# A change to a kernel

A Trainium2 kernel in raw Bass. Each change is traced through the code before it is run; then its result is given, and at the end why.

## The inputs

From the reference program:

~~~python
kernel_name = 'mk_vit_tower_postln_d1_tok_img768_r4_c46509'
~~~

The reference program's inputs, by name, type and shape:

~~~text
x: float32 [64, 3, 96, 96]
L0_tok_ln_gamma: float32 [3840]
L0_tok_ln_beta: float32 [3840]
L0_tok_W: float32 [192, 3840]
L0_tok_b: float32 [192]
L0_attn_Wq: float32 [192, 192]
L0_attn_bq: float32 [192]
L0_attn_Wk: float32 [192, 192]
L0_attn_bk: float32 [192]
L0_attn_Wv: float32 [192, 192]
L0_attn_bv: float32 [192]
L0_attn_rel_table: float32 [255, 192]
L0_attn_Wpk: float32 [192, 192]
L0_attn_bpk: float32 [192]
L0_attn_Wpq: float32 [192, 192]
L0_attn_bpq: float32 [192]
L0_attn_Wo: float32 [192, 192]
L0_attn_bo: float32 [192]
L0_ffn_g1: float32 [192]
L0_ffn_b1: float32 [192]
L0_ffn_g2: float32 [192]
L0_ffn_b2: float32 [192]
L0_ffn_Wr: float32 [192]
L0_ffn_br: float32 []
L0_ffn_Wq: float32 [192, 192]
L0_ffn_bq: float32 [192]
L0_ffn_Wk: float32 [192, 192]
L0_ffn_bk: float32 [192]
L0_ffn_Wv: float32 [192, 192]
L0_ffn_bv: float32 [192]
L0_ffn_Wo: float32 [192, 192]
L0_ffn_bo: float32 [192]
L0_ffn_Wm: float32 [192, 192]
L0_ffn_bm: float32 [192]
L0_ffn_W1: float32 [192, 768]
L0_ffn_bf1: float32 [768]
L0_ffn_W2: float32 [768, 192]
L0_ffn_bf2: float32 [192]
~~~

## The kernel

This version passes the check below. Parts that the changes do not touch are left out, as marked.

~~~python
from contextlib import ExitStack
import concourse.bass as bass
from concourse import mybir
F32 = mybir.dt.float32
ALU = mybir.AluOpType
ACT = mybir.ActivationFunctionType
AX = mybir.AxisListType
P = 128
B = 64
GRID = 6
T = GRID * GRID
D = 192
HALF = D // 2
H = 12
DH = D // H
FF = 4 * D
CH = 3
PATCH = 16
PDIM = PATCH * PATCH * 5 * CH
EPS = 1e-5
NT = B * T // P
TPR = NT // GRID
TOK = B * T
CHUNK = TPR * P
REL = 2 * T - 1
WIN = T + 1
NB = 12
NQ = NB // 2 + 1
ROW = CH * NQ * B
QW = NQ * B
GQ = 3
NR = 4
H3 = 3
GW = H3 * DH
OROWS = 64 + GW
HT_COLS = H * T
PAIRS = B // 2
NSEL = 5
SLOT = NSEL + 1
BIAS_ROWS = ["tok_b", "bv1", "bo1", "b1", "bm", "bo2", "bf2"]
COLS = ["bq1", "bk1", "bpk", "bpq", "bq2", "bk2", "g1", "b1", "g2", "b2", "bv2"]
WCH = 24
NMIX = 9
WRAW = WCH + 6
def build(nc, x, wtok, gam, bet, watt, wout, relt, wffn, w2, brow, col, bf1, br, cst, lower, out):
    with ExitStack() as ctx:
        def sb(name, shape):
            return ctx.enter_context(nc.sbuf_tensor(name, shape, F32))
        def sem(name):
            return ctx.enter_context(nc.semaphore(name))
# ... lines 51 to 59 left out
        bias = sb("bias", [P, len(BIAS_ROWS), D])
        cs = sb("cs", [P, 2 * P + 6 + 2 + 2 + 1 + T])
        colb = sb("colb", [HALF, 2 * len(COLS)])
        bf1s = sb("bf1s", [P, FF // P])
        brs = sb("brs", [P, 1])
        st = sb("st", [P, 128])
        ident = cs[:, 0:P]
        ident2 = cs[:, P:2 * P]
        hmask = cs[0:HALF, 2 * P:2 * P + 6]
        emask = cs[0:HALF, 2 * P + 6:2 * P + 8]
        sidem = cs[:, 2 * P + 8:2 * P + 10]
        imgc = cs[:, 2 * P + 10:2 * P + 11]
        rowc = cs[:, 2 * P + 11:2 * P + 11 + T]
        def brow_bc(name):
            return bias[:, BIAS_ROWS.index(name), :]
        def fcol(name, m):
            k = 2 * COLS.index(name) + m
            return colb[:, k:k + 1]
# ... lines 78 to 120 left out
        FFC = 5 * D + 1 + FF
# ... lines 122 to 170 left out
        idx = ctx.enter_context(nc.sbuf_tensor("idx", [P, 4], mybir.dt.uint32))
# ... lines 172 to 175 left out
        bank = ctx.enter_context(nc.psum_tensor("bank", [P, 8, 512], F32))
        vd = nc.dram_tensor("v_scratch", [TOK, D], F32, kind="Internal").ap()
        v2d = nc.dram_tensor("v2_scratch", [TOK, D], F32, kind="Internal").ap()
        nd = nc.dram_tensor("normed_scratch", [TOK, D], F32, kind="Internal").ap()
        sd = nc.dram_tensor("chosen_scratch", [TOK, D], F32, kind="Internal").ap()
        cd = nc.dram_tensor("c_scratch", [B, T, HT_COLS], F32, kind="Internal").ap()
# ... lines 182 to 238 left out
        s_inv = sem("probs_inv")
        s_nrm = sem("probs_ready")
        pt_ps = sem("probsT_ps")
        pt_sb = sem("probsT_ready")
# ... lines 243 to 315 left out
        XCH = [(0, 1), (1, 3), (3, 5), (5, 7), (7, 9), (9, 11), (11, 12)]
        xv = xs
        def window(i):
            return [(a, 2 * i - 1 + a) for a in range(4) if 0 <= 2 * i - 1 + a < NB]
        def load_x(eng, k):
            r0, r1 = XCH[k]
            for h in range(2):
                eng.dma_start(xs[64 * h:64 * h + 64, r0:r1, :, 1 - h:NQ - h, :],
                              x[64 * h:64 * h + 64, r0:r1, :, :, :]).then_inc(s_x[k], 16)
# ... lines 325 to 328 left out
            def load_w(k):
                sp.dma_start(wraw[:, 6 * k:6 * k + 6, :], wtok[:, 6 * k:6 * k + 6, :]).then_inc(s_w[k], 16)
# ... lines 331 to 339 left out
            sp.dma_start(wos[:, :, :], wout).then_inc(s_wat, 16)
            sp.wait_ge(rsq_ready, NB)
            sp.dma_start(relts, relt).then_inc(s_rel, 16)
            for ip in range(T // 2):
                sp.wait_ge(c_ready, 2 * ip + 2)
                sp.dma_start(cd[:, 2 * ip:2 * ip + 2, :],
                             ax[0:B, 2 * ip * HT_COLS:(2 * ip + 2) * HT_COLS].rearrange("p (i c) -> p i c", i=2)
                             ).then_inc(c_out, 16)
            sp.wait_ge(c_out, 16 * (T // 2))
            sp.wait_ge(ring_zero, 1)
            for k in range(2):
                sp.dma_start(sd.rearrange("(k n p) o -> k p n o", k=2, p=P)[k],
                             ann[:, 0:9 * D].rearrange("p (n o) -> p n o", o=D)).then_inc(zero_out, 16)
            sp.wait_ge(zero_out, 32)
            def load_c(g):
                if g >= 2:
                    sp.wait_ge(s_sum, 2 * g - 2)
                for ib in range(2):
                    sp.dma_start(cring[64 * ib:64 * ib + T, g % 2, :, :],
                                 cd[4 * g + ib:4 * g + ib + 3:2, :, :].rearrange("n i c -> i n c")
                                 ).then_inc(c_in[g % 2], 16)
            def load_v(g):
                if g >= 2:
                    sp.wait_ge(o_ps, 2 * g - 2)
                if g == 0:
                    sp.wait_ge(pad_zero, 1)
                for r in range(H3):
                    sp.dma_start(vbd[T * r:T * r + T, g % 2, :, :].rearrange("p n (k c) -> p (n k) c", c=GW)[:, :, r * DH:(r + 1) * DH],
                                 vd.rearrange("(t b) (k c) -> t (b k) c", b=B, c=GW)[:, 16 * g:16 * g + 16, r * DH:(r + 1) * DH]
                                 ).then_inc(v_in[g % 2], 16)
            load_c(0)
            for g in range(PAIRS // 2):
                if g + 1 < PAIRS // 2:
                    load_c(g + 1)
                if g == 0:
                    for k in range(3):
                        sp.wait_ge(vz_out[k], 32)
                load_v(g)
            sp.wait_ge(s_ps, PAIRS)
            sp.dma_start(wf, wffn).then_inc(s_wf, 16)
            sp.dma_start(w2s, w2).then_inc(s_wf, 16)
            sp.dma_start(lows, lower.partition_broadcast(P)).then_inc(s_low, 16)
            for i in range(GRID):
                sp.wait_ge(n_ready, TPR * (i + 1))
                sp.dma_start(nd[i * CHUNK:(i + 1) * CHUNK, :].rearrange("(n p) o -> p n o", p=P),
                             norm[:, TPR * i:TPR * i + TPR, :]).then_inc(nd_out, 16)
                sp.wait_ge(v2_ready, TPR * (i + 1))
                sp.dma_start(v2d[i * CHUNK:(i + 1) * CHUNK, :].rearrange("(n p) o -> p n o", p=P),
                             v2s[:, TPR * i:TPR * i + TPR, 0:D]).then_inc(v2_out, 16)
            sp.wait_ge(v2_out, 16 * GRID)
            sp.wait_ge(vj_zero, 1)
            for ib in range(2):
                sp.dma_start(vj[64 * ib:64 * ib + T, :, :],
                             v2d.rearrange("(t n e) o -> e t n o", t=T, e=2)[ib]).then_inc(vj_in, 16)
            def load_chosen(i):
                if i >= 4:
                    sp.wait_ge(h2_ready, TPR * (i - 3))
                sp.dma_start(scr[:, TPR * (i % 4):TPR * (i % 4) + TPR, :],
                             sd[i * CHUNK:(i + 1) * CHUNK, :].rearrange("(n p) o -> p n o", p=P)).then_inc(sc_in[i % 4], 16)
            sp.wait_ge(sc_out, 48)
            for i in range(4):
                load_chosen(i)
            for n in range(NT):
                if n in (0, TPR):
                    load_chosen(4 + n // TPR)
                sp.wait_ge(y_out, n + 1)
                sp.dma_start(out[:, 2 * n:2 * n + 2, :].rearrange("b t o -> t b o"), nat[:, n, :]).then_inc(s_out, 16)
            sp.wait_ge(s_out, 16 * NT)
        @block.tensor
        def _(pe):
            def tok_product(n, a, r, first, last):
                k = 0
                for s in range(2):
                    for c in range(CH):
                        q0 = 2 * (n % TPR) + s
                        pe.matmul(bank[:, n % (2 * TPR), 0:D + 1], xs[:, r, c, q0:q0 + 2, :], wg[:, a, s, c, :],
                                  start=(first and k == 0), stop=(last and k == 2 * CH - 1))
                        k += 1
            def tok_squares(i):
                pe.wait_ge(ss_ready, i + 1)
                for n in range(TPR * i, TPR * i + TPR):
                    pe.matmul(bank[:, n % (2 * TPR), D + 8:D + 9], ssum[:, i % 2, n % TPR * P:n % TPR * P + P], ones[:, 0:1],
                              start=True, stop=True).then_inc(tok_ps, 1)
            def tok_row(i):
                rows = window(i)
                for k in range(7):
                    if XCH[k][0] <= rows[-1][1] < XCH[k][1]:
                        pe.wait_ge(s_x[k], 32)
                if i == 0:
                    for a, r in rows:
                        pe.wait_ge(s_x[(r + 1) // 2], 32)
                        pe.wait_ge(wg_ready, {1: 4, 2: 6, 3: 7}[a])
                        for n in range(TPR):
                            tok_product(n, a, r, a == 1, a == 3)
                else:
                    pe.wait_ge(wg_ready, 8)
                    for n in range(TPR * i, TPR * i + TPR):
                        if n >= 2 * TPR:
                            pe.wait_ge(h_ready, n - 2 * TPR + 1)
                        for a, r in rows:
                            tok_product(n, a, r, (a, r) == rows[0], (a, r) == rows[-1])
                        if n == TPR + 1:
                            pe.wait_ge(red_ready, 2)
                            for k in range(2):
                                mm = pe.matmul(bank[:, 6, k * D:(k + 1) * D], ones[:, :], red[:, k, :], start=True, stop=True)
                            mm.then_inc(swcb_ps, 1)
                tok_squares(i)
            def h_turn(n):
                pe.wait_ge(h_ready, n + 1)
                if n >= 2:
                    pe.wait_ge(ht_ready, n - 1)
                for m in range(2):
                    mm = pe.transpose(bank[0:HALF, 6 + n % 2, m * P:(m + 1) * P],
                                      nat[:, n, m * HALF:(m + 1) * HALF], ident)
                mm.then_inc(htr_ps, 1)
            pe.wait_ge(ones_set, 1)
            pe.wait_ge(pads_left, 1)
            pe.wait_ge(pads_right, 1)
            for i in range(GRID):
                tok_row(i)
                if i == 1:
                    pe.wait_ge(s_cst, 16)
                    pe.wait_ge(swb_ready, 2)
                if i:
                    for n in range(TPR * (i - 1), TPR * i):
                        h_turn(n)
            for jj in range(TPR):
                h_turn(TPR * (GRID - 1) + jj)
            pe.wait_ge(s_wat, 32)
            pe.wait_ge(s_rel, 16)
            pe.wait_ge(h_ready, NT)
            for v in range(2):
                for m in range(2):
                    for kk in range(2):
                        mm = pe.matmul(bank[0:HALF, 0, (2 * v + m) * REL:(2 * v + m + 1) * REL],
                                       wat[:, 3 + v, kk, m * HALF:(m + 1) * HALF], relts[:, v, kk, :],
                                       start=(kk == 0), stop=(kk == 1))
            mm.then_inc(pk_ps, 1)
            pe.wait_ge(pk_sb, 1)
            for i in range(GRID):
                pe.wait_ge(ht_ready, TPR * (i + 1))
                for which in range(2):
                    for m in range(2):
                        u = 4 * i + 2 * which + m
                        if u >= 6:
                            o = u - 6
                            if o % 4 < 2:
                                pe.wait_ge(q_ready, 2 * (o // 4) + o % 4 + 1)
                            else:
                                pe.wait_ge(k_ready, 2 * (2 * (o // 4) + o % 4 - 2) + 2)
                        for kk in range(2):
                            mm = pe.matmul(bank[0:HALF, u % 6, 0:CHUNK], wat[:, which, kk, m * HALF:(m + 1) * HALF],
                                           ht[:, kk, i * CHUNK:(i + 1) * CHUNK], start=(kk == 0), stop=(kk == 1))
                        mm.then_inc(qk_ps, 1)
            pe.wait_ge(q_ready, 2 * GRID)
            pe.wait_ge(k_ready, 4 * GRID)
            pe.wait_ge(bd_ready, 4)
            for jp in range(T // 2):
                if jp >= 4:
                    pe.wait_ge(p2c_act, jp - 3)
                    pe.wait_ge(p2c_dve, jp - 3)
                dst = bank[:, jp % 4, 0:H * WIN].rearrange("p (g m e w) -> p g m e w", g=GQ, m=2, e=2)
                for m in range(2):
                    for e in range(2):
                        mm = pe.matmul(dst[:, :, m, e, :],
                                       ke[:, m, e, 2 * jp:2 * jp + 2, :].rearrange("p t b -> p (t b)"),
                                       bdt[:, 1, m, e:6:2, T - 2 - 2 * jp:T - 2 - 2 * jp + WIN],
                                       start=True, stop=True)
                mm.then_inc(p2c_ps, 1)
            for ip in range(T // 2):
                u = ip + T // 2
                if ip < 4:
                    pe.wait_ge(p2c_act, u - 3)
                    pe.wait_ge(p2c_dve, u - 3)
                else:
                    pe.wait_ge(c_ready, 2 * (ip - 3))
                dst = bank[:, u % 4, 0:H * WIN].rearrange("p (g m e w) -> p g m e w", g=GQ, m=2, e=2)
                for m in range(2):
                    mm = pe.matmul(dst[:, :, m, :, :],
                                   qt[:, m, 2 * ip:2 * ip + 2, :].rearrange("p t b -> p (t b)"),
                                   bdt[:, 0, m, :, T - 2 - 2 * ip:T - 2 - 2 * ip + WIN].rearrange("p (g e) w -> p g e w", e=2),
                                   start=True, stop=True)
                mm.then_inc(c2p_ps, 1)
            for n in range(NT):
                if n >= 2:
                    pe.wait_ge(vz_ready, n - 1)
                for kk in range(2):
                    mm = pe.matmul(bank[:, 6 + n % 2, 0:D], ht[:, kk, n * P:(n + 1) * P], wat[:, 2, kk, :],
                                   start=(kk == 0), stop=(kk == 1))
                mm.then_inc(v_ps, 1)
            def scores(n):
                if n >= 2:
                    pe.wait_ge(s_sum, n - 1)
                for m in range(2):
                    for ib in range(2):
                        for g in range(GQ):
                            mm = pe.matmul(bank[64 * ib:64 * ib + T, GQ * (n % 2) + g, m * 2 * T:(m + 1) * 2 * T],
                                           qt[32 * g:32 * g + 32, m, :, 2 * n + ib],
                                           ke[32 * g:32 * g + 32, m, :, :, 2 * n + ib], start=True, stop=True)
                mm.then_inc(s_ps, 1)
            def turn(n):
                pe.wait_ge(s_nrm, n + 1)
                if n:
                    pe.wait_ge(pt_sb, n)
                for k in range(4):
                    mm = pe.transpose(bank[0:H3 * T, 6, k * P:(k + 1) * P],
                                      sring[:, n % NR, k * H3 * T:(k + 1) * H3 * T], ident)
                mm.then_inc(pt_ps, 1)
            def blend(n):
                pe.wait_ge(pt_sb, n + 1)
                pe.wait_ge(v_in[n // 2 % 2], 48 * (n // 4 + 1))
                if n:
                    pe.wait_ge(o_sb, n)
                for ib in range(2):
                    for k in range(4):
                        r0, m = 64 * (k % 2), k // 2
                        mm = pe.matmul(bank[r0:r0 + GW, 7, (2 * m + ib) * T:(2 * m + ib + 1) * T],
                                       vbd[:, n // 2 % 2, 2 * (n % 2) + ib, k * GW:(k + 1) * GW],
                                       ptr[:, n % 2, k, 64 * ib:64 * ib + T], start=True, stop=True)
                mm.then_inc(o_ps, 1)
            def keep_clock(products):
                for _ in range(products):
                    pe.matmul(bank[:, 6, 0:2 * P], ident, cs[:, 0:2 * P], start=True, stop=True)
            pe.wait_ge(vz_ready, NT)
            keep_clock(8)
            pe.wait_ge(sbank_zero, 2)
            pe.wait_ge(c_ready, T)
            for n in range(PAIRS + 4):
                if n < PAIRS:
                    scores(n)
                if n < 3:
                    keep_clock((2, 5, 5)[n])
                if n == 3:
                    pe.wait_ge(pad_zero, 2)
                if 0 <= n - 3 < PAIRS:
                    turn(n - 3)
                if n >= 4:
                    blend(n - 4)
            def wo(i):
                for n in range(TPR * i, TPR * i + TPR):
                    if n >= 2:
                        pe.wait_ge(r_ready, n - 1)
                    for m in range(2):
                        mm = pe.matmul(bank[:, n % 2, 0:D], ot[:, m, 2 * n:2 * n + 2, :].rearrange("p t b -> p (t b)"),
                                       wos[:, m, :], start=(m == 0), stop=(m == 1))
                    mm.then_inc(wo_ps, 1)
            def n_turn(i):
                if i >= 2:
                    pe.wait_ge(nt_ready, 2 * (i - 1))
                for n in range(TPR * i, TPR * i + TPR):
                    pe.wait_ge(n_ready, n + 1)
                    for m in range(2):
                        mm = pe.transpose(bank[0:HALF, 4 + 2 * (i % 2) + m, n % TPR * P:n % TPR * P + P],
                                          norm[:, n, m * HALF:(m + 1) * HALF], ident)
                mm.then_inc(n_ps, 1)
            def v2_row(i):
                pe.wait_ge(nt_ready, 2 * (i + 1))
                for n in range(TPR * i, TPR * i + TPR):
                    if n >= 2:
                        pe.wait_ge(v2_ready, n - 1)
                    for kk in range(2):
                        mm = pe.matmul(bank[:, 2 + n % 2, 0:D + 1], nt_[:, kk, n * P:(n + 1) * P], wf[:, kk, WV:WV + D + 1],
                                       start=(kk == 0), stop=(kk == 1))
                    mm.then_inc(v2_ps, 1)
            pe.wait_ge(o_sb, PAIRS)
            for i in range(GRID + 3):
                if i < GRID:
                    wo(i)
                if 2 <= i < GRID + 2:
                    n_turn(i - 2)
                if i >= 3:
                    if i == 3:
                        pe.wait_ge(s_wf, 32)
                    v2_row(i - 3)
            for i in range(GRID):
                if i == 1:
                    pe.wait_ge(zz_ready, 1)
                    pe.matmul(bank[:, 6, 0:T], ident2, zz[:, :, :].rearrange("p e n -> p (e n)"),
                              start=True, stop=True).then_inc(z_ps, 1)
                for m in range(2):
                    u = 2 * i + m
                    if u >= 2:
                        pe.wait_ge(k2_ready, u - 1)
                    else:
                        pe.wait_ge(r_ready, NT)
                    for kk in range(2):
                        mm = pe.matmul(bank[0:HALF, u % 2, 0:CHUNK], wf[:, kk, WK + m * HALF:WK + (m + 1) * HALF],
                                       nt_[:, kk, i * CHUNK:(i + 1) * CHUNK], start=(kk == 0), stop=(kk == 1))
                    mm.then_inc(k2_ps, 1)
            def mix(n):
                if n == NMIX:
                    pe.wait_ge(pm_ready, 1)
                    pe.wait_ge(as_ready, 3)
                if n >= 2:
                    pe.wait_ge(x2_ready, n - 1)
                else:
                    pe.wait_ge(v2_ready, NT)
                for kk in range(2):
                    mm = pe.matmul(bank[:, 2 + n % 2, 0:D], nt_[:, kk, n * P:(n + 1) * P], wf[:, kk, WM:WM + D],
                                   start=(kk == 0), stop=(kk == 1))
                mm.then_inc(x2_ps, 1)
            for n in range(NMIX):
                mix(n)
            pe.wait_ge(oh_ready, 2)
            for m in range(2):
                pe.matmul(bank[0:HALF, 4 + m, SLOT * B:(SLOT + 1) * B], brow_bc("b1")[:, m * HALF:(m + 1) * HALF], wdiag,
                          start=True, stop=True)
            for m in range(2):
                for n in range(NT):
                    mm = pe.matmul(bank[0:HALF, 4 + m, NSEL * B:SLOT * B], norm[:, n, m * HALF:(m + 1) * HALF], pwd[:, n, :],
                                   start=(n == 0), stop=(n == NT - 1))
            pe.wait_ge(g_in, 48)
            for k in range(3):
                rows = P if k < 2 else B
                for m in range(2):
                    mm = pe.transpose(bank[0:HALF, 4 + m, k * P:k * P + rows], gsb[0:rows, k, m * HALF:(m + 1) * HALF],
                                      ident[0:rows, 0:rows])
            mm.then_inc(gt_ps, 1)
            pe.wait_ge(z_exp, 1)
            pe.wait_ge(g_ready, 2)
            for m in range(2):
                for kk in range(2):
                    mm = pe.matmul(bank[0:HALF, 6 + m, 0:NSEL * B], wf[:, kk, WQ + m * HALF:WQ + (m + 1) * HALF],
                                   gt[:, kk, 0:NSEL, :].rearrange("p s b -> p (s b)"), start=(kk == 0), stop=(kk == 1))
                mm.then_inc(q2_ps, 1)
            pe.wait_ge(x2_ready, NMIX)
            pe.wait_ge(pg_ready, 1)
            for kk in range(2):
                mm = pe.matmul(bank[:, 3, 0:D], gt[:, kk, NSEL:NSEL + 2, :].rearrange("p s b -> p (s b)"),
                               wf[:, kk, WM:WM + D], start=(kk == 0), stop=(kk == 1))
            mm.then_inc(pm_ps, 1)
            pe.wait_ge(qe_ready, 7)
            pe.wait_ge(k2_ready, 2 * GRID)
            for n in range(PAIRS):
                for ib in range(2):
                    for m in range(2):
                        q0 = 32 * (2 * ib + m)
                        mm = pe.matmul(bank[q0:q0 + 32, n // 12, n % 12 * T:n % 12 * T + T], qe[:, m, 2 * n + ib, :],
                                       kt[:, m, :, 2 * n + ib], start=True, stop=True)
                if n % 12 == 11 or n == PAIRS - 1:
                    mm.then_inc(l2_ps, 1)
            def turn2(k):
                pe.wait_ge(l2_ready, 2 * (k // 3 + 1))
                if k >= 2:
                    pe.wait_ge(t2_ready, k - 1)
                for n in range(4):
                    mm = pe.transpose(bank[0:W2X, 4 + k % 2, n * P:(n + 1) * P], s2x[:, 4 * k + n, :], ident)
                mm.then_inc(t2_ps, 1)
            def context(k):
                pe.wait_ge(t2_ready, k + 1)
                if k >= 2:
                    pe.wait_ge(c2_ready, 2 * (k - 1))
                for n in range(4):
                    for m in range(2):
                        c0 = (8 * m + 2 * n) * 32
                        mm = pe.matmul(bank[0:HALF, 6 + k % 2, c0:c0 + 64].rearrange("p (e c) -> p e c", e=2),
                                       vj[:, 4 * k + n, m * HALF:(m + 1) * HALF],
                                       pt2[:, k % 2, n, :].rearrange("p (e m c) -> p e m c", e=2, m=2)[:, :, m, :],
                                       start=True, stop=True)
                mm.then_inc(c2_ps, 1)
            pe.wait_ge(vj_in, 32)
            pe.wait_ge(q2_sb, 2)
            for k in range(PAIRS // 4 + 1):
                if k < PAIRS // 4:
                    turn2(k)
                if k:
                    context(k - 1)
            pe.wait_ge(ctx_ready, 2)
            pe.wait_ge(pm_ready, 1)
            for k in range(3):
                rows = P if k < 2 else B
                for m in range(2):
                    mm = pe.matmul(bank[0:rows, 3 + k, 0:D], o2t[:, m, :, :].rearrange("p s b -> p (s b)")[:, k * P:k * P + rows],
                                   wf[:, m, WO:WO + D], start=(m == 0), stop=(m == 1))
                mm.then_inc(as_ps, 1)
            for n in range(NMIX, NT):
                mix(n)
            def n2_turn(i):
                if i:
                    pe.wait_ge(n2t_ready, 2 * i)
                for n in range(TPR * i, TPR * i + TPR):
                    pe.wait_ge(n2_ready, n + 1)
                    for m in range(2):
                        mm = pe.transpose(bank[0:HALF, 2 + m, n % TPR * P:n % TPR * P + P],
                                          mrg[:, 2 + i % 2, n % TPR, m * HALF:(m + 1) * HALF], ident)
                mm.then_inc(n2_ps, 1)
            def ffn1(i):
                pe.wait_ge(n2t_ready, 2 * (i + 1))
                for k in range(FF // P):
                    u = 6 * i + k
                    if u >= 2:
                        pe.wait_ge(f1_ready, u - 1)
                    for kk in range(2):
                        mm = pe.matmul(bank[:, 4 + u % 2, 0:CHUNK], wf[:, kk, W1 + k * P:W1 + (k + 1) * P],
                                       nt_[:, kk, i * CHUNK:(i + 1) * CHUNK], start=(kk == 0), stop=(kk == 1))
                    mm.then_inc(f1_ps, 1)
            def ffn2(n):
                i, j = n // TPR, n % TPR
                pe.wait_ge(f1_ready, 6 * (i + 1))
                if n >= 2:
                    pe.wait_ge(y_ready, n - 1)
                for k in range(FF // P):
                    mm = pe.matmul(bank[:, 6 + n % 2, 0:D], hid[:, i % 3, k, j * P:(j + 1) * P], w2s[:, k, :],
                                   start=(k == 0), stop=(k == FF // P - 1))
                mm.then_inc(f2_ps, 1)
            for i in range(1, GRID + 2):
                if 1 <= i <= GRID:
                    n2_turn(i - 1)
                if i >= 2:
                    for n in range(TPR * (i - 2), TPR * (i - 1)):
                        ffn2(n)
                if 1 <= i <= GRID:
                    ffn1(i - 1)
        @block.vector
        def _(dve):
            dve.memset(xs[0:64, :, :, 0, :].rearrange("p r c b -> p (r c) b"), 0.0).then_inc(pads_left, 1)
            dve.memset(wgf[:, :, D:D + 1], 1.0).then_inc(wc_ready, 1)
            dve.wait_ge(wc_ready, 1)
            dve.memset(wg[0:64, 1:3, 1, :, D:D + 1], 2.0).then_inc(wg_ready, 1)
            dve.memset(wg[64:128, 1:3, 0, :, D:D + 1], 2.0).then_inc(wg_ready, 1)
            dve.wait_ge(s_gb, 32)
            def gained(k):
                dve.wait_ge(s_w[k], 16)
                scale = gams[:, 6 * k:6 * k + 6].unsqueeze(2).to_broadcast([P, 6, D])
                dst = wgf[:, 6 * k:6 * k + 6, 0:D] if k < 4 else wgc.rearrange("p a c o -> p (a c) o")
                return dve.tensor_tensor(dst, wraw[:, 6 * k:6 * k + 6, :], scale, ALU.mult)
            def centre_in(a):
                s0, s1 = wg[64:128, 1 + a, 0, :, 0:D], wg[0:64, 1 + a, 1, :, 0:D]
                dve.tensor_tensor(s0, s0, wgc[64:128, a, :, :], ALU.add).then_inc(wg_ready, 1)
                dve.tensor_tensor(s1, s1, wgc[0:64, a, :, :], ALU.add).then_inc(wg_ready, 1)
            gained(1).then_inc(wc_ready, 1)
            gained(4).then_inc(wc_ready, 1)
# ... lines 772 to 778 left out
            def channel_sum(r):
                dve.wait_ge(sq_ready, r + 1)
                dve.tensor_reduce(rsq[:, r % 6, :], sq[:, r % 2, :, :].rearrange("p c q -> p q c"), AX.X,
                                  ALU.add).then_inc(rsq_ready, 1)
            def window_squares(i):
                dve.wait_ge(eu_ready, i + 1)
                if i >= 2:
                    dve.wait_ge(tok_ps, TPR * (i - 1))
                dve.scalar_tensor_tensor(side1, esum[i % 2], sidem[:, 1:2], usum[i % 2], ALU.mult, ALU.add).then_inc(ss_part, 1)
                dve.scalar_tensor_tensor(esum[i % 2], esum[i % 2], sidem[:, 0:1], usum[i % 2], ALU.mult,
                                         ALU.add).then_inc(ss_part, 1)
                dve.wait_ge(ss_part, 2 * i + 2)
                dve.tensor_tensor(ssum[:, i % 2, :], side1[:, 0:CHUNK], esum[i % 2][:, B:B + CHUNK], ALU.add).then_inc(ss_ready, 1)
# ... lines 792 to 862 left out
            def win(u, par, flip):
                w = bank[64 * par:64 * par + 64, u % 4, 0:H * WIN].rearrange("p (h w) -> p h w", w=WIN)
                return w[:, :, 1 - par:1 - par + T]
# ... lines 866 to 888 left out
            def v3(t):
                return t.rearrange("p (h j) -> p h j", j=T)
            def total(n):
                dve.wait_ge(s_exp, n + 1)
                dve.tensor_reduce(rs[0:100, n % NR, :], v3(sring[0:100, n % NR, :]), AX.X, ALU.add).then_inc(s_tot, 1)
                dve.wait_ge(s_tot, n + 1)
                dve.reciprocal(rs[0:100, n % NR, :], rs[0:100, n % NR, :]).then_inc(s_inv, 1)
# ... lines 896 to 900 left out
                def by_group(t):
                    return t.rearrange("p g (m c) -> p g m c", m=2)
# ... lines 903 to 912 left out
            def step(ins):
                steps[0] += 1
                ins.then_inc(dve_step, 1)
            def settle():
                dve.wait_ge(dve_step, steps[0])
            def moments(k, i, src):
                for j in range(TPR):
                    step(dve.bn_stats(stats[:, j, :], src[:, TPR * i + j, :]))
                settle()
                for j in range(TPR):
                    step(dve.bn_aggr(lnb[:, k, TPR * i + j, 0:2], stats[:, j, :]))
                settle()
            def lnv(k, i, c):
                return lnb[:, k, TPR * i:TPR * i + TPR, c]
            def centre(k, dst, src, n, c=2):
                return dve.tensor_scalar(dst, src, lnb[:, k, n, 0:1], lnb[:, k, n, c:c + 1], ALU.subtract, ALU.mult)
            def resid(i):
                for n in range(TPR * i, TPR * i + TPR):
                    dve.wait_ge(wo_ps, n + 1)
                    dve.wait_ge(hb_ready, n + 1)
                    dve.tensor_tensor(nat[:, n, :], bank[:, n % 2, 0:D], nat[:, n, :], ALU.add).then_inc(r_ready, 1)
                dve.wait_ge(r_ready, TPR * (i + 1))
                moments(0, i, nat)
                dve.tensor_scalar(lnv(0, i, 2), lnv(0, i, 1), EPS, None, ALU.add).then_inc(ln_var, 1)
                dve.tensor_scalar(lnv(0, i, 3), lnv(0, i, 1), 1.0 + EPS, EPS * EPS, ALU.mult, ALU.add).then_inc(ln_var, 1)
            def n_norm(i):
                dve.wait_ge(ln_rstd, i + 1)
                for n in range(TPR * i, TPR * i + TPR):
                    centre(0, norm[:, n, :], nat[:, n, :], n, 3).then_inc(n_ready, 1)
                dve.scalar_tensor_tensor(nb1[:, TPR * i:TPR * i + TPR], lnv(0, i, 0), -1.0, lnv(0, i, 2), ALU.mult,
                                         ALU.mult).then_inc(nb_ready, 1)
# ... lines 944 to 1071 left out
            def n2_norm(i):
                dve.wait_ge(ln2_rstd, i + 1)
                if i >= 2:
                    dve.wait_ge(n2_ps, i - 1)
                for n in range(TPR * i, TPR * i + TPR):
                    centre(1, mrg[:, 2 + i % 2, n % TPR, :], norm[:, n, :], n).then_inc(n2_ready, 1)
            def final(i):
                for n in range(TPR * i, TPR * i + TPR):
                    dve.wait_ge(f2_ps, n + 1)
                    dve.wait_ge(res_ready, n + 1)
                    dve.tensor_tensor(nat[:, n, :], bank[:, 6 + n % 2, 0:D], nat[:, n, :], ALU.add).then_inc(y_ready, 1)
                dve.wait_ge(y_ready, TPR * (i + 1))
                moments(2, i, nat)
                dve.tensor_scalar(lnv(2, i, 2), lnv(2, i, 1), EPS, None, ALU.add).then_inc(ln3_var, 1)
            def out_norm(i):
                dve.wait_ge(ln3_rstd, i + 1)
                for n in range(TPR * i, TPR * i + TPR):
                    centre(2, nat[:, n, :], nat[:, n, :], n).then_inc(y_out, 1)
# ... lines 1090 to 1097 left out
        def _(act):
            for k in range(2):
                load_x(act, k)
            act.dma_start(cs[:, :], cst).then_inc(s_cst, 16)
            act.wait_ge(pads_left, 1)
            act.wait_ge(pads_right, 1)
            def squares(r):
                act.wait_ge(s_x[(r + 1) // 2], 32)
                if r >= 2:
                    act.wait_ge(rsq_ready, r - 1)
                act.activation(sq[:, r % 2, :, :].rearrange("p c q -> p (c q)"),
                               xs[:, r, :, :, :].rearrange("p c q b -> p (c q b)"), ACT.Square).then_inc(sq_ready, 1)
# ... lines 1110 to 1134 left out
            def pt_copy(n):
                act.wait_ge(pt_ps, n + 1)
                if n >= 2:
                    act.wait_ge(o_ps, n - 1)
                act.copy(ptr[0:H3 * T, n % 2, :, :], bank[0:H3 * T, 6, :].rearrange("p (k c) -> p k c", k=4)[:, :, 0:100]).then_inc(pt_sb, 1)
            def o_copy(n):
                act.wait_ge(o_ps, n + 1)
                act.copy(ot[:, :, :, 2 * n:2 * n + 2].rearrange("p m t b -> p m b t"),
                         bank[0:OROWS, 7, 0:4 * T].rearrange("p (m b t) -> p m b t", m=2, b=2)).then_inc(o_sb, 1)
# ... lines 1144 to 1154 left out
            def router_exp():
                act.wait_ge(z_ps, 1)
                act.wait_ge(nbr_ready, 1)
                act.activation(rt[:, :], bank[:, 6, 0:T], ACT.Exp, scale=-1.0, bias=nbr[:, :]).then_inc(z_exp, 1)
            def turned(i, ps_ready, sb_ready, b, gain, shift):
                act.wait_ge(ps_ready, i + 1)
                for m in range(2):
                    act.activation(nt_[:, m, i * CHUNK:(i + 1) * CHUNK], bank[0:HALF, b + m, 0:CHUNK], ACT.Identity,
                                   scale=fcol(gain, m), bias=fcol(shift, m)).then_inc(sb_ready, 1)
# ... lines 1164 to 1179 left out
            def mix_out(n):
                act.wait_ge(x2_ps, n + 1)
                act.copy(mixed[:, n, :], bank[:, 2 + n % 2, 0:D]).then_inc(x2_ready, 1)
# ... lines 1183 to 1207 left out
        def _(pool):
            def rstd_tok(i):
                pool.wait_ge(tvar, i + 1)
                pool.tensor_tensor(rst[:, :], st[:, 3 * TPR:4 * TPR], nhalf[:, 0:TPR], ALU.pow).then_inc(trstd, 1)
# ... lines 1212 to 1217 left out
            def beta_w():
                pool.wait_ge(wg_ready, 8)
                pool.wait_ge(wc_ready, 4)
                pool.wait_ge(s_gb, 32)
                pool.tensor_tensor(wraw, wraw, bets[:, :].unsqueeze(2).to_broadcast([P, WRAW, D]), ALU.mult).then_inc(wb_ready, 1)
# ... lines 1223 to 1243 left out
            for n in range(PAIRS + 1):
# ... lines 1245 to 1249 left out
                if n:
# ... lines 1251 to 1253 left out
                    pool.tensor_tensor(sv, sv, rs[0:100, k % NR, :].unsqueeze(2).to_broadcast([100, H, T]),
                                       ALU.mult).then_inc(s_nrm, 1)
            def rstd(k, i, var_ready, rstd_ready):
                pool.wait_ge(var_ready, i + 1)
                pool.tensor_tensor(lnb[:, k, TPR * i:TPR * i + TPR, 2], lnb[:, k, TPR * i:TPR * i + TPR, 2], nhalf[:, 0:TPR],
                                   ALU.pow).then_inc(rstd_ready, 1)
# ... lines 1260 to 1275 left out
            def shift_mix(n):
                pool.wait_ge(x2_ready, n + 1)
                pool.tensor_tensor(mixed[:, n, :], mixed[:, n, :], brow_bc("bm"), ALU.add).then_inc(mb_ready, 1)
# ... lines 1279 to 1287 left out
            def residual(n):
                pool.wait_ge(h2_ready, n + 1)
                pool.tensor_tensor(nat[:, n, :], nat[:, n, :], norm[:, n, :], ALU.add).then_inc(res_part, 1)
                pool.wait_ge(res_part, n + 1)
                pool.tensor_tensor(nat[:, n, :], nat[:, n, :], brow_bc("bf2"), ALU.add).then_inc(res_ready, 1)
# ... lines 1293 to 1300 left out
def kernel(**a):
# ... lines 1302 to 1320 left out
    def split(w):
        return w.reshape(2, HALF, -1).transpose(1, 0, 2)
    A, F = "L0_attn_", "L0_ffn_"
# ... lines 1324 to 1361 left out
    for name, v in arrays.items():
        feed[f"in_{name}"] = np.ascontiguousarray(v)
        args.append(nc.dram_tensor(f"in_{name}", feed[f"in_{name}"].shape, F32, kind="ExternalInput").ap())
    args.append(nc.dram_tensor("out_0", (B, T, D), F32, kind="ExternalOutput").ap())
# ... lines 1366 to 1369 left out
~~~

## The check

Each version is built for the chip and then run in the instruction-level simulator with its race detector on. The run must end, and the outputs must be finite and agree with the reference within bounds. A version can fail by a data race, a semaphore race, a deadlock, NaN or inf, wrong values, a read of memory that it has not written, or a refusal by the build. The simulator fills memory that was never written with NaN and refuses most reads of bytes that still belong to an earlier tile.

## Change 1, to the kernel above

~~~diff
--- before.py
+++ after.py
@@ -568,7 +568,9 @@
                 if n < PAIRS:
                     scores(n)
                 if n < 3:
-                    keep_clock((2, 5, 5)[n])
+                    keep_clock((4, 8, 8)[n])
+                elif n < PAIRS:
+                    keep_clock(3)
                 if n == 3:
                     pe.wait_ge(pad_zero, 2)
                 if 0 <= n - 3 < PAIRS:
~~~

### Trace

1. The single hunk sits in the tensor engine's attention loop `for n in range(PAIRS + 4)`, with PAIRS = 32.
   - For n = 0, 1, 2 the counts rise from 2, 5, 5 to 4, 8, 8.
   - For n = 3..31 a new `keep_clock(3)` runs between `scores(n)` and `turn(n - 3)`.
   - Each product writes `bank[:, 6, 0:2 * P]`, that is bank 6, columns 0..255, all 128 partitions. It reads `ident` and `cs[:, 0:2 * P]`. No semaphore is waited on or incremented.

2. Operands. Stationary `ident` is 128 columns wide and moving is 256 fp32 columns. The output of 256 fp32 is 1 KiB, inside one 2 KiB bank. `cs` landed earlier (`pe.wait_ge(s_cst, 16)`), and the same call already runs as `keep_clock(8)`. The instruction is legal and its sources are written.

3. Trips n = 0, 1, 2: does anything still use bank 6? Its last users before the fillers are the V products, `bank[:, 6 + n % 2, 0:D]`, and `pe.wait_ge(vz_ready, NT)` stands before `keep_clock(8)`. Scores use `GQ * (n % 2) + g`, banks 0..5. The first transpose into bank 6 comes at n = 3. The longer counts at n = 0..2 only repeat writes to a bank with no printed reader at that time, so they close.

4. Trip n = 3. Queue order is scores(3), three products into bank 6, `pe.wait_ge(pad_zero, 2)`, turn(0). turn(0) waits `s_nrm >= 1` and writes bank 6, columns 0..511, on partitions 0..107 (`H3 * T` = 108). Matmuls complete in program order, so the filler lands before the transposes, and they overwrite it with `start`-style transposes. No pt_copy has been released, because `pt_ps` is 0. This trip closes.

5. Still in trip 3, turn(0) raises `pt_ps` to 1. The scalar engine then runs `act.wait_ge(pt_ps, n + 1)` with n = 0 and `act.copy(ptr[0:H3 * T, 0, :, :], bank[0:H3 * T, 6, :]...)`. It reads columns 0..99 of each 128-column block, including 0..99 and 128..227, and raises `pt_sb` to 1 only at completion. blend(-1) does not exist, so trip 3 ends with no wait on `pt_sb`.

6. Trip n = 4. scores(4) waits `s_sum >= 3`, then `keep_clock(3)` writes bank 6, columns 0..255. Has the engine waited for pt_copy(0), `pt_sb >= 1`? In this trip that wait appears in turn(1) (`if n: pe.wait_ge(pt_sb, n)`) and in blend(0) (`pe.wait_ge(pt_sb, n + 1)`). Both come after the filler. The filler and the copy touch the same bytes, on partitions 0..107.

7. Could `s_sum >= 3` order it indirectly? That value releases score banks of pair 2, whose products were issued in trip 2, before turn(0). The lines that raise `s_sum` are left out. Pair 2's sum should need `s_ps` of pair 2 and a ring slot `n % NR` = 2, which is not yet used by an earlier pair. Nothing printed makes it depend on pt_copy(0), and its typical moment is before turn(0) is issued.

8. Middle trip n = 16. turn(12) was issued at the end of trip 15. blend(11) in trip 15 waited `pt_sb >= 12`, which covers copies 0..11. The copy of turn(12) would be `pt_sb = 13`, first awaited by turn(13), after the filler. scores(16) waits `s_sum >= 15`, pair 14; a slot reuse there concerns pair 10, not the copy of pair 12. The gap is the same.

9. Last filler trip n = 31. turn(27) precedes it, blend(26) waited `pt_sb >= 27`, and copy 27 needs 28. The gap is the same. For n = 32..35 no filler runs.

10. Consequence. The Trainium skill's PSUM page states that a tensor-engine write and a scalar-engine read of one bank and quadrant at once raise a collision with no arbitration. If the filler lands before the copy, columns 0..255 hold identity values, so probabilities for groups k = 0 and 1 would become finite garbage. Either way the accesses are unordered.

11. Deadlock or counts: no increment was added or removed, so every wait threshold still matches. The `nd`, `vd` and later phases are untouched.

12. Ranking. The one fault is the unordered write to bank 6 against `pt_copy(n - 4)`, first at n = 4 and repeated on every later filler trip. Wrong values would be its downstream effect, but the race is met first. The left-out `s_sum` lines are the only place that could hide an ordering, and the buffers involved give no cause for one. The forecast is a data race.

Verdict before the run: it fails with a data race (chance of passing: 5 in 100).

### Result

The version failed with a data race.

~~~text
PsumBankConflict: PSUM bank conflict (core 0): Activation READ(bank) and the earlier PE WRITE(bank) both use PSUM bank 6, partitions 0-31, and nothing orders them: the earlier instruction is PE instruction #750 and engine Activation is only synchronized with PE instructions through #735.
Prior Instruction I-1239 :  PE Matmult out=[dt.float32@bank_set+3072:[[4096, 128], [1, 256]]] in=[dt.float32@cs_set:[[303, 128], [1, 256]], dt.float32@cs_set:[[303, 128], [1, 128]]] start_tensor_calc=True stop_tensor_calc=True tile_size=(128, 128) tile_position=(0, 0) 
Current Instruction I-4580 : ACT TensorCopy wait:S[probsT_ps]>=1 out=[dt.float32@arena_ring_set:[[2736, 108], [1, 400]]] in=[dt.float32@bank_set+3072:[[4096, 108], [128, 4], [1, 100]]]  update:S[probsT_ready]++1
~~~

## Trying a fix

Step 6 found it: PE instruction #750 is a filler of trip 4, Activation's read is `pt_copy(0)`, ordered only through turn(0), #735. The repair can await `pt_sb >= n - 3` before each filler from n = 4; waiting there keeps its place and count.

~~~diff
--- before.py
+++ after.py
@@ -571,4 +571,6 @@
                     keep_clock((4, 8, 8)[n])
                 elif n < PAIRS:
+                    if n >= 4:
+                        pe.wait_ge(pt_sb, n - 3)
                     keep_clock(3)
                 if n == 3:
~~~

At trip n the last transposes before the filler are turn(n - 4), and their copy raises `pt_sb` to n - 3, so every earlier read of bank 6 is finished. The next copy waits on turn(n - 3), queued after the filler. The same trip's turn already waits for this count, so no new deadlock cycle arises and no count changes. The risk left is an unprinted reader of bank 6, which the earlier fillers make unlikely. Chance of passing: 94 in 100.

The patched version passed the check.

The run confirms that the added `pe.wait_ge(pt_sb, n - 3)` cures the race in the simulator; the patched version was not run on a chip. All fillers and their counts stay. What goes is the overlap of a filler with the copy of pair n - 4. The wait adds no order for the transposes, since `turn(n - 3)` already awaits the same count. Placing the filler inside `turn`, after its own `pt_sb` wait, is another place to mend.

## Why change 1 failed

The rule comes from the Trainium skill's PSUM page: a TensorE write and a ScalarE read of one bank and quadrant must be kept apart by a semaphore. The page measures a collision error and wrong reads, so a chip is exposed too.

Before the change, fillers in this loop ran only at n < 3, ahead of `turn(0)`. After `turn(0)`, which has no earlier copy to wait for, every write to bank 6 in the loop followed a `pt_sb` wait.

The trace in hindsight. Step 6 decided it: the filler of trip 4 stands ahead of both `pt_sb` waits, and the message names exactly that pair.

Step 7 rested on the left-out lines that raise `s_sum`. The message settles the doubt, because it says that nothing orders the pair and calls the filler the earlier instruction. The middle and last trips of steps 8 and 9 recount correctly, and the patched version passed with the wait on all filler trips from n = 4. In step 10, "hold identity values" is a guess for columns 128..255, because the contents of `ident2` are not printed.

To carry over. When filler matmuls are added to a loop and write a PSUM bank that another engine evacuates, check that the wait on the previous evacuation stands before the filler, and not only before the next useful write to that bank.
